# A change to a kernel

A Trainium2 kernel in Tile. Each change is traced through the code before it is run; then its result is given, and at the end why.

## The inputs

From the reference program:

~~~python
kernel_name = 'mk_adj_ffn_d1_adj_512_3b07e3'
def setup_inputs(seed: int = 0):
    np.random.seed(seed)
    _w = jnp.asarray
    def _rec_inputs():
        import jax
        import jax.numpy as jnp
        _gk = jax.random.key(seed)
        x = -0.0005207 + 1.001 * jax.random.normal(jax.random.fold_in(_gk, 1), (4096, 512), jnp.float32)
        _w = (1.0 + jnp.arange(4096, dtype=jnp.float32)) ** -0.5
        _w = _w / _w.mean()
        _pij = jnp.clip(0.00390625 * _w[:, None] * _w[None, :], 0.0, 1.0)
        _a = jax.random.uniform(jax.random.fold_in(_gk, 2), (4096, 4096)) < _pij
        _af = _a.astype(jnp.float32)
        adj = _af
        return x, adj
    x, adj = _rec_inputs()
    def _L0_gnn_setup():
        import jax, jax.numpy as jnp
        import numpy as np
        N = 4096
        INPUT_DIM = 512
        KEY_DIM = 64
        OUT_DIM = 512
        N_HEADS = 8
        IDENTITY_BIAS = 0.01
        MASK_VAL = 1e+16
        def _xavier(key, shape, gain=np.sqrt(2.0)):
            std = gain * np.sqrt(2.0 / (shape[-2] + shape[-1]))
            return jax.random.normal(key, shape, dtype=jnp.float32) * np.float32(std)
        key = jax.random.key(seed)
        kx, ka, kk, kq, kv, ko = jax.random.split(key, 6)
        node_matrix = jax.random.normal(kx, (N, INPUT_DIM), dtype=jnp.float32)
        adjacency_matrix = jax.random.bernoulli(ka, 0.01, (N, N)).astype(jnp.float32)
        Wks = _xavier(kk, (N_HEADS, INPUT_DIM, KEY_DIM))
        Wqs = _xavier(kq, (N_HEADS, INPUT_DIM, KEY_DIM))
        Wvs = _xavier(kv, (N_HEADS, INPUT_DIM, KEY_DIM))
        Wo = _xavier(ko, (N_HEADS, KEY_DIM, OUT_DIM))
        return {'node_matrix': node_matrix, 'adjacency_matrix': adjacency_matrix, 'Wks': Wks, 'Wqs': Wqs, 'Wvs': Wvs, 'Wo': Wo}
    _L0_gnn_all = _L0_gnn_setup()
    _L0_gnn_in = {k: v for k, v in _L0_gnn_all.items() if k in ('Wks', 'Wqs', 'Wvs', 'Wo', )}
    del _L0_gnn_all
    def _L0_ffn_setup():
        import jax, jax.numpy as jnp
        import numpy as np
        B, T, D = (4, 2048, 512)
        E, H, K = (8, 512, 2)
        key = jax.random.key(seed)
        ks = jax.random.split(key, 8)
        s_in = 1.0 / np.sqrt(D)
        s_h = 1.0 / np.sqrt(H)
        return {'x': jax.random.normal(ks[0], (B, T, D), dtype=jnp.float32), 'Wg': jax.random.uniform(ks[1], (D, E), jnp.float32, -s_in, s_in), 'bg': jax.random.uniform(ks[2], (E,), jnp.float32, -s_in, s_in), 'W1': jax.random.uniform(ks[3], (E, D, H), jnp.float32, -s_in, s_in), 'b1': jax.random.uniform(ks[4], (E, H), jnp.float32, -s_in, s_in), 'W2': jax.random.uniform(ks[5], (E, H, H), jnp.float32, -s_h, s_h), 'b2': jax.random.uniform(ks[6], (E, H), jnp.float32, -s_h, s_h)}
    _L0_ffn_all = _L0_ffn_setup()
    _L0_ffn_in = {k: v for k, v in _L0_ffn_all.items() if k in ('Wg', 'bg', 'W1', 'b1', 'W2', 'b2', )}
    del _L0_ffn_all
    return {
        "x": x,
        "adj": adj,
        "L0_gnn_Wks": _L0_gnn_in["Wks"],
        "L0_gnn_Wqs": _L0_gnn_in["Wqs"],
        "L0_gnn_Wvs": _L0_gnn_in["Wvs"],
        "L0_gnn_Wo": _L0_gnn_in["Wo"],
        "L0_ffn_Wg": _L0_ffn_in["Wg"],
        "L0_ffn_bg": _L0_ffn_in["bg"],
        "L0_ffn_W1": _L0_ffn_in["W1"],
        "L0_ffn_b1": _L0_ffn_in["b1"],
        "L0_ffn_W2": _L0_ffn_in["W2"],
        "L0_ffn_b2": _L0_ffn_in["b2"],
    }
~~~

## The kernel

This version passes the check below. Parts that the changes do not touch are left out, as marked.

~~~python
import math
from contextlib import ExitStack
import concourse.bass as bass
import concourse.tile as tile
from concourse import mybir
from concourse.bass import ts
from concourse.masks import make_identity
from concourse._compat import with_exitstack
F32 = mybir.dt.float32
BF16 = mybir.dt.bfloat16
I32 = mybir.dt.int32
AF = mybir.ActivationFunctionType
ALU = mybir.AluOpType
AX = mybir.AxisListType
PSUM = bass.MemoryType.PSUM
DRAM = bass.MemoryType.DRAM
P = 128
EPS = 1e-5
IDENTITY_BIAS = 0.01
MASK_VAL = 1e16
LISTED = [
    28, 20, 18, 16, 15, 14, 13, 13, 12, 12, 11, 11, 11, 10, 10, 10,
    10, 10, 9, 9, 9, 9, 9, 9, 9, 8, 8, 8, 8, 8, 8, 8,
]
@with_exitstack
def kernel_body(
    ctx: ExitStack,
    tc: tile.TileContext,
    x: bass.AP,
    adj: bass.AP,
    adjT: bass.AP,
    Wks: bass.AP,
    Wqs: bass.AP,
    Wvs: bass.AP,
    Wo: bass.AP,
    Wg: bass.AP,
    bg: bass.AP,
    W1: bass.AP,
    b1: bass.AP,
    W2: bass.AP,
    b2: bass.AP,
    out: bass.AP,
):
    nc = tc.nc
    N, D = x.shape
    H, KD = Wo.shape[0], Wo.shape[1]
    E, _, HID = W1.shape
    DC = D // P
    HC = HID // P
    NT = N // P
    TB = 512
    NTB = N // TB
    TPB = TB // P
    NP = H * KD // P
    KV = 2 * H * KD
    SP, PE = mybir.EngineType.SP, mybir.EngineType.PE
    DIAG = math.exp(IDENTITY_BIAS)
    LOW, HIGH = 1e-25, 1e37
    R = N + P
    NB = (2 * N + E * (P - 1)) // P
    W = D + 4
    listed = [min(n, NT) for n in LISTED]
    at = [sum(listed[:i]) for i in range(NT + 1)]
    const = ctx.enter_context(tc.tile_pool(name="const", bufs=1))
    dram = ctx.enter_context(tc.tile_pool(name="dram", bufs=1, space=DRAM))
    qT_d = dram.tile([P, NP, N], F32, name="qT_d")
    kT_d = dram.tile([P, NP, N], F32, name="kT_d")
    kv_d = dram.tile([N + 1, KV], F32, name="kv_d")
    xs_d = dram.tile([E * R + P, W], F32, name="xs_d")
    adjT_rows = adjT.rearrange("i k q -> (i k) q")
    ident = const.tile([P, P], F32, name="ident")
    make_identity(nc, ident)
    ones = const.tile([P, P], BF16, name="ones")
    nc.vector.memset(ones, 1.0)
    below = const.tile([P, P], BF16, name="below")
# ... lines 76 to 79 left out
    number = const.tile([P, 1], F32, name="number")
    nc.gpsimd.iota(number, pattern=[[0, 1]], base=0, channel_multiplier=1,
                   allow_small_or_imprecise_dtypes=True)
    key_of = const.tile([P, at[NT]], I32, name="key_of")
    mask_of = const.tile([P, at[NT]], I32, name="mask_of")
    longer = const.tile([P, NT], F32, name="longer")
    fine = const.tile([P, NT, 2], F32, name="fine")
    wo = const.tile([P, NP, D], F32, name="wo")
    Q4 = P // 4
    wg = const.tile([P, DC, Q4], F32, name="wg")
    nc.vector.memset(wg, 0.0)
    bg_sb = const.tile([P, E], F32, name="bg_sb")
    gather4 = const.tile([P, E], F32, name="gather4")
# ... lines 93 to 95 left out
    start_e = const.tile([P, E], F32, name="start_e")
    nc.gpsimd.iota(start_e, pattern=[[R, E]], base=0, channel_multiplier=0,
                   allow_small_or_imprecise_dtypes=True)
    before = const.tile([P, E, E], F32, name="before")
# ... lines 100 to 102 left out
    kth = const.tile([P, 2, E], F32, name="kth")
    nc.vector.memset(kth[:, 0], 0.0)
    nc.vector.memset(kth[:, 1], 1.0)
    ids = const.tile([P, NT], F32, name="ids")
    nc.gpsimd.iota(ids, pattern=[[P, NT]], base=0, channel_multiplier=1,
                   allow_small_or_imprecise_dtypes=True)
    count = const.tile([P, E], BF16, name="count")
    nc.vector.memset(count, 0.0)
    nth = const.tile([P, NB], F32, name="nth")
    nc.gpsimd.iota(nth, pattern=[[1, NB]], base=0, channel_multiplier=0,
                   allow_small_or_imprecise_dtypes=True)
    full = const.tile([P, NT], F32, name="full")
    nc.gpsimd.iota(full, pattern=[[P, NT]], base=0, channel_multiplier=0,
                   allow_small_or_imprecise_dtypes=True)
    first = const.tile([P, NB], F32, name="first")
    table = const.tile([1, 2 * NB + E], I32, name="table")
    redo = const.tile([1, 1], I32, name="redo")
    def mean_var(pool, mv, xin, name):
        stats = pool.tile([P, nc.vector.BN_STATS_DIM], F32, tag="stats", name=f"stats_{name}")
        nc.vector.bn_stats(stats, xin)
        nc.vector.bn_aggr(mv[:, :2], stats)
    def inverse_root(mv):
        m, v, r, t = (mv[:, :, j] for j in range(4))
        nc.vector.tensor_scalar_add(v, v, EPS)
        nc.vector.tensor_scalar(
            r.bitcast(I32), v.bitcast(I32), -0.5, float(0x5F3759DF), op0=ALU.mult, op1=ALU.add
        )
        for _ in range(3):
            nc.vector.scalar_tensor_tensor(t, r, -0.5, r, op0=ALU.mult, op1=ALU.mult)
            nc.vector.tensor_mul(t, t, v)
            nc.vector.scalar_tensor_tensor(r, t, 1.5, r, op0=ALU.add, op1=ALU.mult)
        nc.vector.scalar_tensor_tensor(t, m, -1.0, r, op0=ALU.mult, op1=ALU.mult)
    def normalize(dst, xin, mv):
        nc.scalar.activation(dst, xin, AF.Identity, bias=mv[:, 3:4], scale=mv[:, 2:3])
    def transposed(psum, dst, src, name, tag="pt"):
        pt = psum.tile([P, DC, P], F32, tag=tag, name=f"pt_{name}")
        for c in range(DC):
            nc.tensor.transpose(pt[:, c, :], src[:, ts(c, P)], ident)
        nc.scalar.copy(dst, pt)
    C = N // P
    G = 4
    NX = C + 3
    CHUNK = 14
    with tc.tile_pool(name="adjT", bufs=3) as ap, tc.tile_pool(
        name="wqkv", bufs=1
    ) as wp, tc.tile_pool(name="p1", bufs=3) as work, tc.tile_pool(
        name="p1b", bufs=2
    ) as block, tc.tile_pool(name="lists", bufs=2) as lp, tc.tile_pool(
        name="ps1t", bufs=2, space=PSUM
    ) as ps_t, tc.tile_pool(name="ps1", bufs=3, space=PSUM) as ps, tc.tile_pool(
        name="ps1a", bufs=1, space=PSUM
    ) as ps_a, tc.tile_pool(
        name="ps1l", bufs=2, space=PSUM
    ) as ps_l, tc.manual_schedule():
        w = {n: wp.tile([P, DC, H * KD], F32, name=f"w{n}") for n in "kvq"}
        xts = {}
        def load_x(i):
            xts[i] = work.tile([P, D], F32, tag="xt", bufs=6, name=f"xt_{i}")
            nc.sync.dma_start(out=xts[i], in_=x[ts(i, P), :])
        for i in range(TPB):
            load_x(i)
        for n, src, queue in (("k", Wks, nc.scalar), ("v", Wvs, nc.scalar), ("q", Wqs, nc.sync)):
            for c in range(DC):
                queue.dma_start(out=w[n][:, c], in_=src[ts(c, P), :])
        nc.sync.dma_start(
            out=wo, in_=Wo.rearrange("h k o -> (h k) o").rearrange("(c p) o -> p c o", p=P)
        )
        nc.sync.dma_start(out=wg[:, :, :E], in_=Wg.rearrange("(c p) e -> p c e", p=P))
        nc.sync.dma_start(out=bg_sb, in_=bg.partition_broadcast(P))
        one_f = lp.tile([P, NT], F32, bufs=1, name="one_f")
        nc.vector.memset(one_f, 1.0)
        step = lp.tile([P, P], BF16, bufs=1, name="step")
# ... lines 175 to 178 left out
        other = lp.tile([P, NT], F32, bufs=1, name="other")
        part = lp.tile([P, NT], F32, bufs=1, name="part")
# ... lines 181 to 188 left out
        slots = lp.tile([P, max(listed) * P], F32, bufs=1, name="slots")
        nc.gpsimd.iota(slots, pattern=[[1, max(listed) * P]], base=0, channel_multiplier=0,
                       allow_small_or_imprecise_dtypes=True)
        slot_of = lp.tile([P, NT], F32, bufs=1, name="slot_of")
        nc.gpsimd.iota(slot_of, pattern=[[P, NT]], base=P, channel_multiplier=1,
                       allow_small_or_imprecise_dtypes=True)
        room = lp.tile([P, NT], F32, bufs=1, name="room")
        for i in range(NT):
            nc.gpsimd.memset(room[:, i : i + 1], float(listed[i] * P))
        again_c = lp.tile([P, G, C], F32, bufs=1, name="again_c")
        zero = lp.tile([1, KV], F32, bufs=1, name="zero")
        def list_constants():
            nc.vector.tensor_sub(step, ident, step)
            nc.vector.tensor_mul(other, other, part)
            nc.vector.tensor_scalar(other, other, -1.0, 1.0, op0=ALU.mult, op1=ALU.add)
            nc.vector.memset(again_c, 1.0)
            nc.vector.memset(again_c[:, :, 0:1], 0.0)
            nc.vector.memset(zero, 0.0)
            nc.sync.dma_start(out=kv_d[N : N + 1, :], in_=zero)
        adj_in, flags, base, row_x, started, rows_of = {}, {}, {}, {}, {}, {}
        def load_adj(i):
            adj_in[i] = ap.tile([P, C, P], F32, tag="a", name=f"adjT_{i}")
            nc.sync.dma_start(out=adj_in[i], in_=adjT[i, :N].rearrange("(p c) q -> p c q", c=C))
        def neighbours(i):
            g, j = divmod(i, G)
            if j == 0:
                flags[g] = lp.tile([P, G, C], F32, tag="flags", name=f"flags_{g}")
            nc.vector.tensor_reduce(flags[g][:, j, :], adj_in.pop(i), axis=AX.X, op=ALU.max)
        def count_1(g):
            f = flags.pop(g)
            nc.vector.tensor_mul(
                f, f, other[:, ts(g, G)].unsqueeze(2).to_broadcast([P, G, C])
            )
            upto = lp.tile([P, G, C], F32, tag="upto", name=f"upto_{g}")
# ... lines 223 to 226 left out
            x_g = lp.tile([P, G, NX], BF16, tag="x", name=f"x_{g}")
            nc.vector.tensor_copy(x_g[:, :, :C], upto)
            row_x[g] = x_g
        def count_2(g):
            x_g = row_x[g]
            pb = ps_a.tile([P, 2, G], F32, tag="a", name=f"pb_{g}")
            nc.tensor.matmul(pb[:, 0], below, x_g[:, :, C - 1], start=True, stop=True)
            nc.tensor.matmul(pb[:, 1], ones, x_g[:, :, C - 1], start=True, stop=True)
            base[g] = pb
        def count_3(g):
            x_g, pb = row_x[g], base[g]
            b = lp.tile([P, G], F32, tag="base", name=f"base_{g}")
            nc.vector.tensor_copy(b, pb[:, 0])
            nc.vector.tensor_tensor(longer[:, ts(g, G)], pb[:, 1], room[:, ts(g, G)], op=ALU.is_gt)
            most = lp.tile([P, G, NT], F32, tag="most", name=f"most_{g}")
            nc.vector.tensor_tensor(
# ... lines 243 to 245 left out
            hi = lp.tile([P, G], F32, tag="hi", name=f"hi_{g}")
            nc.vector.tensor_reduce(hi, most, axis=AX.X, op=ALU.add)
            lo = lp.tile([P, G], F32, tag="lo", name=f"lo_{g}")
# ... lines 249 to 253 left out
        def steps(g):
            pd = ps_a.tile([P, G, NX], F32, tag="a", name=f"pd_{g}")
            nc.tensor.matmul(pd, step, row_x[g], start=True, stop=True)
            x_g = lp.tile([P, G, NX], BF16, tag="dx", name=f"dx_{g}")
            nc.scalar.copy(x_g, pd)
            row_x[g] = x_g
        def begun(i):
            g, j = divmod(i, G)
            n = listed[i] * P
            started[i] = lp.tile([P, n], BF16, tag="started", name=f"started_{i}")
            nc.gpsimd.tensor_scalar(
                started[i], slots[:, :n], base[g][:, j : j + 1], None, op0=ALU.is_ge
            )
        def chunks(i):
            return [(t0, min(CHUNK, listed[i] - t0)) for t0 in range(0, listed[i], CHUNK)]
        def list_rows(i, k):
            g, j = divmod(i, G)
            t0, m = chunks(i)[k]
            pr = ps_l.tile([P, CHUNK, NX], F32, tag="l", name=f"pr_{i}_{t0}")
            for t in range(m):
                nc.tensor.matmul(
                    pr[:, t, :], started[i][:, ts(t0 + t, P)], row_x[g][:, j, :],
                    start=True, stop=True,
                )
            rows_of[i, k] = pr
        def list_keys(i, k):
            t0, m = chunks(i)[k]
            pr = rows_of.pop((i, k))
            within = lp.tile([P, m], F32, tag="within", name=f"within_{i}_{t0}")
            nc.vector.scalar_tensor_tensor(
# ... lines 284 to 287 left out
            past = lp.tile([P, m, C], F32, tag="past", name=f"past_{i}_{t0}")
# ... lines 289 to 292 left out
            key = lp.tile([P, m], F32, tag="key", name=f"key_{i}_{t0}")
# ... lines 294 to 301 left out
        def tokens_1(i):
            b, t = divmod(i, TPB)
            if t == 0:
                mvs[b] = block.tile([P, TPB, 4], F32, tag="mv", name=f"mv_{b}")
            mean_var(work, mvs[b][:, t], xts[i], f"a{i}")
            if b == 0 and t == 0:
                inverse_root(mvs[b][:, :1])
            elif t == TPB - 1:
                inverse_root(mvs[b][:, int(b == 0) :])
        def tokens_2(i):
            b, t = divmod(i, TPB)
            xns[i] = work.tile([P, D], F32, tag="xn", name=f"xn_{i}")
            normalize(xns[i], xts.pop(i), mvs[b][:, t])
        def tokens_3(i):
            b, t = divmod(i, TPB)
            if t == 0:
                xTs[b] = block.tile([P, DC, TB], F32, tag="xT", name=f"xT_{b}")
            transposed(ps_t, xTs[b][:, :, ts(t, P)], xns.pop(i), f"a{i}")
        def lists_at(g, s):
            def rows(i):
                for k in range(len(chunks(i))):
                    list_rows(i, k)
                    if k:
                        list_keys(i, k - 1)
            def keys(i):
                list_keys(i, len(chunks(i)) - 1)
            i = g * G
            if s == 0:
                count_1(g)
                return [lambda: count_2(g)]
            if s == 1:
                count_3(g)
                begun(i)
                return [lambda: steps(g)]
            if s == 2:
                begun(i + 1)
                return []
            if s == 3:
                return [lambda: rows(i)]
            if s == 4:
                keys(i)
                begun(i + 2)
                return [lambda: rows(i + 1)]
            if s == 5:
                keys(i + 1)
                begun(i + 3)
                return [lambda: rows(i + 2)]
            if s == 6:
                keys(i + 2)
                return [lambda: rows(i + 3)]
            keys(i + 3)
            return []
        def project_kv(b, t):
            i = b * TPB + t
            row = work.tile([P, 2, H * KD], F32, tag="kv", name=f"kv_{i}")
            for s, n in enumerate("kv"):
                pv = ps.tile([P, H * KD], F32, tag="mm", name=f"p{n}_{i}")
                for c in range(DC):
                    nc.tensor.matmul(
                        pv, xTs[b][:, c, ts(t, P)], w[n][:, c, :],
                        start=(c == 0), stop=(c == DC - 1),
                    )
                nc.scalar.copy(row[:, s], pv)
            nc.sync.dma_start(out=kv_d[ts(i, P), :], in_=row.rearrange("p s d -> p (s d)"))
        def project_q(b, p, qT):
            pq = ps.tile([P, TB], F32, tag="mm", name=f"pq_{b}_{p}")
            for c in range(DC):
                nc.tensor.matmul(
                    pq, w["q"][:, c, ts(p, P)], xTs[b][:, c, :],
                    start=(c == 0), stop=(c == DC - 1),
                )
            nc.scalar.mul(qT[:, p, :], pq, KD ** -0.5)
# ... lines 374 to 386 left out
        for u in range(8 * NTB + 1):
# ... lines 388 to 395 left out
            if b < NTB:
# ... lines 397 to 405 left out
                else:
                    if s == 4:
                        qT = block.tile([P, NP, TB], F32, tag="qT", name=f"qT_{b}")
                    project_q(b, s - 4, qT)
                    if s == 7:
                        nc.sync.dma_start(out=qT_d[:, :, ts(b, TB)], in_=qT)
                if b + 1 < NTB and s >= 4:
                    tokens_3(nxt + s - 4)
            if u - 2 in load_at:
                neighbours(load_at[u - 2])
            for f in due:
                f()
    def gate_0(pt, row):
        for c in range(DC):
            nc.tensor.transpose(pt[:, c, :], row[:, ts(c, P)], ident)
    def gate_1(i, xT, psum, tag):
        pg = psum.tile([P, P], F32, tag=tag, name=f"pg_{i}")
        for c in range(DC):
            nc.tensor.matmul(
                pg[c * Q4 : (c + 1) * Q4], wg[:, c, :], xT[:, c, :], start=True, stop=True,
                tile_position=(0, c * Q4),
            )
        return pg
    def gate_2(i, pg, pool):
        l4 = pool.tile([P, P], F32, tag="l4", name=f"l4_{i}")
        nc.scalar.copy(l4, pg)
        return l4
    def gate_3(i, l4, psum, tag):
        pl = psum.tile([P, E], F32, tag=tag, name=f"pl_{i}")
        nc.tensor.matmul(pl, l4, gather4, start=True, stop=True)
        return pl
    def route_1(m, l, pool, name):
        own = l.unsqueeze(3).to_broadcast([P, m, E, E])
        other = l.unsqueeze(2).to_broadcast([P, m, E, E])
        ahead = pool.tile([P, m, E, E], F32, tag="ahead", name=f"ahead_{name}")
        nc.vector.tensor_tensor(ahead, other, own, op=ALU.is_gt)
        same = pool.tile([P, m, E, E], F32, tag="same", name=f"same_{name}")
        nc.vector.tensor_tensor(same, other, own, op=ALU.is_equal)
        nc.vector.tensor_mul(same, same, before.unsqueeze(1).to_broadcast([P, m, E, E]))
        nc.vector.tensor_add(ahead, ahead, same)
        rank = pool.tile([P, m, E], F32, tag="rank", name=f"rank_{name}")
        nc.vector.tensor_reduce(rank, ahead, axis=AX.X, op=ALU.add)
        chosen = pool.tile([P, m, E], BF16, tag="chosen", name=f"chosen_{name}")
        nc.vector.tensor_single_scalar(chosen, rank, 2.0, op=ALU.is_lt)
        counts = pool.tile([P, m, E], BF16, tag="counts", name=f"counts_{name}")
        nc.vector.tensor_copy(counts, count.unsqueeze(1).to_broadcast([P, m, E]))
        if m > 1:
            more = pool.tile([P, E], F32, tag="chosen_m", name=f"chosen_m_{name}")
# ... lines 454 to 460 left out
    def route_2(m, chosen, counts, psum, tag, name):
        pp = psum.tile([P, m, E], F32, tag=tag, name=f"pp_{name}")
        nc.tensor.matmul(pp, below, chosen, start=True, stop=False)
        for j in range(m - 1):
            nc.tensor.matmul(
                pp[:, j + 1 :], ones,
                chosen[:, j].unsqueeze(1).to_broadcast([P, m - 1 - j, E]),
                start=False, stop=False,
            )
        nc.tensor.matmul(pp, ones, counts, start=False, stop=True)
        return pp
    def route_3(m, l, rank, pp, rows, pool, name):
        place = pool.tile([P, m, E], F32, tag="place", name=f"place_{name}")
        nc.vector.tensor_add(place, pp, start_e.unsqueeze(1).to_broadcast([P, m, E]))
        is_k = pool.tile([P, m, 2, E], F32, tag="is_k", name=f"is_k_{name}")
        nc.vector.tensor_tensor(
            is_k, rank.unsqueeze(2).to_broadcast([P, m, 2, E]),
            kth.unsqueeze(1).to_broadcast([P, m, 2, E]), op=ALU.is_equal,
        )
        part = pool.tile([P, m, 2, E], F32, tag="part", name=f"part_{name}")
        top = pool.tile([P, m, 2], F32, tag="top", name=f"top_{name}")
        nc.vector.tensor_mul(part, is_k, l.unsqueeze(2).to_broadcast([P, m, 2, E]))
        nc.vector.tensor_reduce(top, part, axis=AX.X, op=ALU.add)
        slot = pool.tile([P, m, 2], F32, tag="slot", name=f"slot_{name}")
        nc.vector.tensor_mul(is_k, is_k, place.unsqueeze(2).to_broadcast([P, m, 2, E]))
        nc.vector.tensor_reduce(slot, is_k, axis=AX.X, op=ALU.add)
        slot_i = pool.tile([P, m, 2], I32, tag="slot_i", name=f"slot_i_{name}")
        nc.vector.tensor_copy(slot_i, slot)
        less = pool.tile([P, m], F32, tag="less", name=f"less_{name}")
        nc.vector.tensor_sub(less, top[:, :, 1], top[:, :, 0])
        nc.scalar.activation(less, less, AF.Exp)
        more = pool.tile([P, m], F32, tag="more", name=f"more_{name}")
        nc.vector.tensor_scalar_add(more, less, 1.0)
        nc.vector.reciprocal(more, more)
        nc.vector.tensor_mul(rows[:, :, D + 1], less, more)
        nc.vector.tensor_sub(rows[:, :, D + 2], more, rows[:, :, D + 1])
        nc.vector.tensor_copy(rows[:, :, D + 3], slot[:, :, 0])
        return slot_i
    scatters = []
    def route_4(rows, slot_i, j, k):
        s = nc.gpsimd.indirect_dma_start(
            out=xs_d, out_offset=bass.IndirectOffsetOnAxis(ap=slot_i[:, j, k : k + 1], axis=0),
            in_=rows[:, j, :], in_offset=None,
        )
        for t in scatters:
            tc.declare_no_dep(s.ins, t.ins, reason="other rows")
        scatters.append(s)
    why = "computed from counts that sum to 2 N"
    def finish_routing(pool, psum, blank):
        pn = psum.tile([P, E], F32, name="pn")
        nc.tensor.matmul(pn, ones, count, start=True, stop=True)
        many = pool.tile([P, E], F32, name="many")
        nc.vector.tensor_copy(many, pn)
        more = pool.tile([P, E, NT], F32, name="more")
# ... lines 515 to 518 left out
        tiles_e = pool.tile([P, E], F32, name="tiles_e")
        nc.vector.tensor_reduce(tiles_e, more, axis=AX.X, op=ALU.add)
        none = pool.tile([P, E], F32, name="none")
        nc.vector.memset(none, 0.0)
        upto = pool.tile([P, E], F32, name="upto_e")
# ... lines 524 to 526 left out
        past = pool.tile([P, NB, E], F32, name="past_e")
# ... lines 528 to 531 left out
        expert = pool.tile([P, NB], F32, name="expert")
# ... lines 533 to 546 left out
        nc.vector.tensor_add(first, first, number.to_broadcast([P, NB]))
        nc.sync.dma_start(out=xs_d[E * R : E * R + P, :], in_=blank)
        for e in range(E):
            last = nc.values_load(
                table[:, 2 * NB + e : 2 * NB + e + 1], engines=(SP,), min_val=e * R,
                max_val=e * R + N, skip_runtime_bounds_check_because=why,
            )
            s = nc.sync.dma_start(out=xs_d[bass.ds(last, P), :], in_=blank)
            for t in scatters:
                tc.declare_no_dep(s.ins, t.ins, reason="other rows")
            scatters.append(s)
    w1_cm = tc.tile_pool(name="w1", bufs=1)
    w1p = w1_cm.__enter__()
    w1 = w1p.tile([P, E, DC, HID], F32, name="w1")
    blank = w1p.tile([P, W], F32, name="blank")
    nc.vector.memset(blank, 0.0)
    nc.gpsimd.iota(blank[:, D : D + 1].bitcast(I32), pattern=[[0, 1]], base=N,
                   channel_multiplier=1)
    nc.sync.dma_start(out=out[N : N + P, :], in_=blank[:, :D])
    AHEAD = 9
    GROUPS = [4] * (NT // 4 - 1) + [2, 1, 1]
    with tc.tile_pool(name="kv", bufs=AHEAD + 1) as kvp, tc.tile_pool(
        name="p2", bufs=4
    ) as work, tc.tile_pool(name="p2a", bufs=2) as two, tc.tile_pool(
        name="p2o", bufs=1
    ) as single, tc.tile_pool(name="p3", bufs=2) as small, tc.tile_pool(
        name="ps_s", bufs=3, space=PSUM
    ) as ps_s, tc.tile_pool(name="ps_o", bufs=1, space=PSUM) as ps_o, tc.tile_pool(
        name="ps_k", bufs=1, space=PSUM
    ) as ps_k, tc.tile_pool(name="ps_e", bufs=2, space=PSUM) as ps_e:
        order = tc.manual_schedule()
        order.__enter__()
        ones32 = single.tile([P, Q4], F32, name="ones32")
        nc.vector.memset(ones32, 1.0)
        eye_d = single.tile([P, P], F32, name="eye_d")
        nc.vector.tensor_scalar_mul(eye_d, ident, DIAG)
        half_q = single.tile([P, 2, Q4], F32, name="half_q")
        nc.vector.memset(half_q, 0.0)
        spread = single.tile([P, NP, P], F32, name="spread")
        nc.vector.memset(spread, 0.0)
        for j in range(2):
            nc.vector.memset(half_q[:, j, j * Q4 // 2 : (j + 1) * Q4 // 2], 1.0)
        for p in range(NP):
            u, j = divmod(p, 2)
            for r in range(2):
                row = (2 * u + r) * Q4 + j * Q4 // 2
                nc.vector.tensor_copy(
                    spread[:, p, r * KD : (r + 1) * KD],
                    ident[:, row : row + 1].to_broadcast([P, KD]),
                )
        q_in, x_in, kv, mask, kT, es, po, acc = {}, {}, {}, {}, {}, {}, {}, {}
        items = [(i, c) for i in range(NT) for c in range(-1, listed[i])]
        group_of, groups = {}, []
        for m in GROUPS:
            i0 = sum(GROUPS[: len(groups)])
            groups.append((i0, m))
            for i in range(i0, i0 + m):
                group_of[i] = len(groups) - 1
        def load_q(i):
            q_in[i] = two.tile([P, NP, P], F32, tag="q", name=f"q_{i}")
            nc.sync.dma_start(out=q_in[i], in_=qT_d[:, :, ts(i, P)])
        def load_x(i):
            x_in[i] = two.tile([P, D], F32, tag="xt", name=f"xr_{i}")
            nc.sync.dma_start(out=x_in[i], in_=x[ts(i, P), :])
        def fetch(n):
            i, c = items[n]
            kv[n] = kvp.tile([P, KV], F32, tag="kv", name=f"kv_{i}_{c}")
            mask[n] = kvp.tile([P, P], F32, tag="mask", name=f"mask_{i}_{c}")
            if c < 0:
                nc.sync.dma_start(out=kv[n], in_=kv_d[ts(i, P), :])
                nc.sync.dma_start(out=mask[n], in_=adjT[i, ts(i, P), :])
                return
            s = slice(at[i] + c, at[i] + c + 1)
            for to, src, of in ((kv[n], kv_d, key_of), (mask[n], adjT_rows, mask_of)):
                nc.gpsimd.indirect_dma_start(
                    out=to, out_offset=None, in_=src,
                    in_offset=bass.IndirectOffsetOnAxis(ap=of[:, s], axis=0),
                )
                if waiting:
                    waiting.pop(0)()
        waiting = []
        def turn(n):
            kT[n] = work.tile([P, NP, P], F32, tag="kT", bufs=3, name=f"kT_{n}")
            pk = ps_k.tile([P, 2, TB], F32, tag="k", name=f"pk_{n}")
            for p in range(NP):
                for r in range(2):
                    half = slice(r * KD, (r + 1) * KD)
                    nc.tensor.transpose(
                        pk[:, r, ts(p, KD)], kv[n][half, ts(p, P)], ident[half, half]
                    )
            nc.scalar.copy(
                kT[n].rearrange("k p (r j) -> k r p j", r=2),
                pk[:, :, : NP * KD].rearrange("k r (p j) -> k r p j", p=NP),
            )
        def scores(n):
            i, c = items[n]
            s = [ps_s.tile([P, NP, P], F32, tag="s", name=f"s{r}_{i}_{c}") for r in range(2)]
            k = kT.pop(n)
            for p in range(NP):
                for r in range(2):
                    rows = slice(r * KD, (r + 1) * KD)
                    nc.tensor.matmul(
                        s[r][:, p, :], k[rows, p, :], q_in[i][rows, p, :],
                        start=True, stop=True,
                    )
            if c < 0:
                e = two.tile([P, 2 * NP, P], F32, tag="acc", name=f"acc_{i}")
                acc[i] = e
            else:
                e = work.tile([P, 2 * NP, P], F32, tag="e", name=f"e_{i}_{c}")
            for r in range(2):
                nc.scalar.activation(e[:, r * NP : (r + 1) * NP], s[r], AF.Exp)
            es[n] = e
        def masked(n):
            e, m = es[n], mask.pop(n)
            if items[n][1] < 0:
                nc.vector.tensor_max(m, m, eye_d)
            nc.vector.tensor_mul(e, e, m.unsqueeze(1).to_broadcast([P, 2 * NP, P]))
        def values(n):
            i, c = items[n]
            e = es.pop(n)
            if c < 0:
                po[i] = ps_o.tile([P, NP, P], F32, tag="o", name=f"po_{i}")
            v = kv.pop(n)[:, H * KD :]
            for p in range(NP):
                for r in range(2):
                    h = 2 * p + r
                    nc.tensor.matmul(
                        po[i][r * KD : (r + 1) * KD, p, :], v[:, ts(h, KD)], e[:, r * NP + p, :],
                        start=(c < 0 and p == 0), stop=(c == listed[i] - 1),
                        skip_group_check=True,
                    )
            if c >= 0:
                nc.vector.tensor_add(acc[i], acc[i], e)
        osb, sums, rinv, rb, py, mv, row, lg, x2T, l4 = ({} for _ in range(10))
        ranks, slots_i = {}, {}
        LAST = 6
        jobs = []
        first_of_step = []
        def piece(i, k):
            g = group_of[i]
            i0, m = groups[g]
            j = i - i0
            if k == 1:
                sums[i] = ps_e.tile([P, P], F32, tag="e", name=f"sums_{i}")
                a = acc.pop(i)
                for t in range(2):
                    for q in range(4):
                        u, r = divmod(q, 2)
                        nc.tensor.matmul(
                            sums[i][q * Q4 : (q + 1) * Q4], half_q[:, t],
                            a[:, r * NP + 2 * u + t, :], start=(t == 0), stop=(t == 1),
                            tile_position=(0, q * Q4), skip_group_check=True,
                        )
            if k == 2:
                rinv[i] = single.tile([P, P], F32, tag="rinv", name=f"rinv_{i}")
                nc.vector.reciprocal(rinv[i], sums[i])
                test = single.tile([P, P], F32, tag="test", name=f"test_{i}")
                nc.scalar.activation(test, sums.pop(i), AF.Copy, accum_out=fine[:, i, 0:1])
                load_x(i)
            if k == 3:
                rb[i] = ps_e.tile([P, NP, P], F32, tag="e", name=f"rb_{i}")
                for p in range(NP):
                    nc.tensor.matmul(rb[i][:, p], spread[:, p], rinv[i], start=True, stop=True)
                test = single.tile([P, P], F32, tag="test", name=f"test2_{i}")
                nc.scalar.activation(test, rinv.pop(i), AF.Copy, accum_out=fine[:, i, 1:2])
            if k == 4:
                nc.vector.tensor_mul(osb[i], osb[i], rb.pop(i))
            if k == 5:
                py[i] = ps_e.tile([P, D], F32, tag="e", name=f"py_{i}")
                o = osb.pop(i)
                for p in range(NP):
                    nc.tensor.matmul(
                        py[i], o[:, p, :], wo[:, p, :], start=(p == 0), stop=(p == NP - 1)
                    )
            if k == 6:
                if j == 0:
                    row[g] = small.tile([P, m, W], F32, tag="rows", name=f"rows_{g}")
                    lg[g] = small.tile([P, m, E], F32, tag="l", name=f"l_{g}")
                    mv[g] = small.tile([P, m, 4], F32, tag="mv", name=f"mv_{g}")
                    nc.vector.tensor_copy(
                        row[g][:, :, D].bitcast(I32), ids[:, i0 : i0 + m]
                    )
                y = row[g][:, j, :D] if m > 1 else x_in[i]
                nc.vector.tensor_add(y, x_in[i], py.pop(i))
                nc.sync.dma_start(out=out[ts(i, P), :], in_=y)
                mean_var(small, mv[g][:, j], y, f"b{i}")
                if j == m - 1:
                    jobs.extend(route(g))
                if m > 1:
                    x_in.pop(i)
        def route(g):
            i0, m = groups[g]
            def norm(j):
                y = row[g][:, j, :D]
                normalize(y, y if m > 1 else x_in.pop(i0), mv[g][:, j])
            def start():
                inverse_root(mv[g])
                return lambda: norm(0)
            def turn_x(j):
                pt = ps_e.tile([P, DC, P], F32, tag="e", name=f"pt_b{i0 + j}")
                gate_0(pt, row[g][:, j, :D])
                def then():
                    x2T[j] = single.tile([P, DC, P], F32, tag="x2T", name=f"x2T_{i0 + j}")
                    nc.scalar.copy(x2T[j], pt)
                return then
            def product(j):
                pg = gate_1(i0 + j, x2T.pop(j), ps_e, "e")
                def then():
                    l4[j] = gate_2(i0 + j, pg, single)
                return then
            def logits(j):
                pl = gate_3(i0 + j, l4.pop(j), ps_e, "e")
                def then():
                    nc.vector.tensor_add(lg[g][:, j], pl, bg_sb)
                    if j + 1 < m:
                        norm(j + 1)
                return then
            def rank():
                ranks[g] = route_1(m, lg[g], small, f"{g}")
            def place():
                r, chosen, counts = ranks.pop(g)
                pp = route_2(m, chosen, counts, ps_e, "e", f"{g}")
                def then():
                    slots_i[g] = route_3(m, lg.pop(g), r, pp, row[g], small, f"{g}")
                    for t in range(m):
                        for s in range(2):
                            waiting.append(lambda t=t, s=s: route_4(row[g], slots_i[g], t, s))
                return then
            todo = [start]
            for j in range(m):
                todo += [lambda j=j: turn_x(j), lambda j=j: product(j), lambda j=j: logits(j)]
            return todo + [rank, place]
        left = []
        def begin():
            while first_of_step:
                first_of_step.pop(0)()
        def later(n):
            busy = False
            for n0, i in left:
                piece(i, n - n0)
                busy = busy or n - n0 in (1, 3, 5)
            if jobs and not busy:
                then = jobs.pop(0)()
                if then:
                    first_of_step.append(then)
        load_q(0)
        for n in range(AHEAD):
            fetch(n)
        for n in range(3):
            turn(n)
        for n in range(2):
            scores(n)
            masked(n)
        loads = list(range(E))
        for n, (i, c) in enumerate(items):
            begin()
            if n + AHEAD < len(items):
                fetch(n + AHEAD)
            if c == 2 and i + 1 < NT:
                load_q(i + 1)
            if n >= 60 and n % 20 == 0 and loads:
                e = loads.pop(0)
                nc.sync.dma_start(out=w1[:, e], in_=W1[e].rearrange("(c p) f -> p c f", p=P))
            if c < 0 and i:
                osb[i - 1] = single.tile([P, NP, P], F32, tag="o", bufs=2, name=f"o_{i - 1}")
                nc.scalar.copy(osb[i - 1], po.pop(i - 1))
            if n + 3 < len(items):
                turn(n + 3)
            if n + 2 < len(items):
                scores(n + 2)
            values(n)
            later(n)
            if n + 2 < len(items):
                masked(n + 2)
            if c == listed[i] - 1:
                left.append((n, i))
        order.__exit__(None, None, None)
        osb[NT - 1] = single.tile([P, NP, P], F32, tag="o", bufs=2, name=f"o_{NT - 1}")
        nc.scalar.copy(osb[NT - 1], po.pop(NT - 1))
        n = len(items)
        while n <= len(items) + LAST or jobs or first_of_step:
            begin()
            later(n)
            while waiting:
                waiting.pop(0)()
            n += 1
        bad = small.tile([P, NT, 3], F32, name="bad")
        nc.vector.tensor_single_scalar(bad[:, :, 0], fine[:, :, 0], HIGH, op=ALU.is_lt)
        nc.vector.tensor_single_scalar(bad[:, :, 1], fine[:, :, 1], 1.0 / LOW, op=ALU.is_lt)
        nc.vector.tensor_single_scalar(bad[:, :, 2], longer, 0.5, op=ALU.is_lt)
        least = small.tile([P, 1], F32, name="least")
        nc.vector.tensor_reduce(least, bad, axis=AX.XY, op=ALU.min)
        nc.vector.tensor_single_scalar(least, least, 0.5, op=ALU.is_lt)
        pf = ps_e.tile([P, 1], F32, tag="e", name="pf")
        nc.tensor.matmul(pf[:1], least, ones32[:, :1], start=True, stop=True)
        nc.vector.tensor_copy(redo, pf[:1])
    w2_cm = tc.tile_pool(name="w2", bufs=1)
    w2p = w2_cm.__enter__()
    w2 = w2p.tile([P, E, HC, D], F32, name="w2")
    for e in range(E):
        nc.scalar.dma_start(out=w2[:, e], in_=W2[e].rearrange("(c p) f -> p c f", p=P))
    with tc.tile_pool(name="end", bufs=1) as pool, tc.tile_pool(
        name="ps_end", bufs=1, space=PSUM
    ) as psum:
        finish_routing(pool, psum, blank)
    again = nc.values_load(
        redo, min_val=0, max_val=P, skip_runtime_bounds_check_because="counts partitions"
    )
    with tc.If(again > 0):
        with tc.tile_pool(name="g0", bufs=1) as one, tc.tile_pool(
            name="g0t", bufs=1, space=PSUM
        ) as ps_t, tc.For_i(0, N, P) as t0:
            k = one.tile([P, D], F32, name="gkr")
            nc.sync.dma_start(out=k, in_=kv_d[bass.ds(t0, P), : H * KD])
            kt = one.tile([P, NP, P], F32, name="gkT")
            transposed(ps_t, kt, k, "gk")
            nc.sync.dma_start(out=kT_d[:, :, bass.ds(t0, P)], in_=kt)
        v_d = kv_d[:N, H * KD :].rearrange("(c p) d -> p c d", p=P)
        with tc.tile_pool(name="g1", bufs=1) as one, tc.tile_pool(
            name="g2", bufs=2
        ) as work, tc.tile_pool(name="gs", bufs=2, space=PSUM) as ps_s, tc.tile_pool(
            name="gt", bufs=2, space=PSUM
        ) as ps_t, tc.tile_pool(name="go", bufs=1, space=PSUM) as ps_o, tc.tile_pool(
            name="ge", bufs=1, space=PSUM
        ) as ps_e, tc.For_i(0, N, P) as t0:
            q = one.tile([P, NP, P], F32, name="gq")
            nc.sync.dma_start(out=q, in_=qT_d[:, :, bass.ds(t0, P)])
            xt = one.tile([P, D], F32, name="gx")
            nc.sync.dma_start(out=xt, in_=x[bass.ds(t0, P), :])
            po = ps_o.tile([P, H, KD], F32, name="gpo")
            rinv = one.tile([P, H], F32, name="grinv")
            for h in range(H):
                pr, r0 = divmod(h * KD, P)
                s = one.tile([P, N], F32, tag="gs", name=f"gs_{h}")
                nc.sync.dma_start(out=s, in_=adj[bass.ds(t0, P), :])
                d = s[:, bass.ds(t0, P)]
                nc.vector.tensor_max(d, d, ident)
# ... lines 885 to 889 left out
                for j in range(N // TB):
                    k = work.tile([P, TB], F32, tag="gk", name=f"gk_{h}_{j}")
                    nc.sync.dma_start(out=k, in_=kT_d[:, pr, ts(j, TB)])
                    pss = ps_s.tile([P, TB], F32, tag="s", name=f"gps_{h}_{j}")
                    nc.tensor.matmul(
# ... lines 895 to 897 left out
                    new = work.tile([P, 1], F32, tag=f"top{j}", name=f"gtop_{h}_{j}")
                    nc.vector.tensor_tensor_reduce(
                        out=s[:, ts(j, TB)], in0=pss, in1=s[:, ts(j, TB)], scale=1.0,
                        scalar=-3.0e38 if top is None else top,
                        op0=ALU.add, op1=ALU.max, accum_out=new,
                    )
                    top = new
                neg = work.tile([P, 1], F32, tag="neg", name=f"gneg_{h}")
                nc.vector.tensor_scalar_mul(neg, top, -1.0)
                total = work.tile([P, 1], F32, tag="total", name=f"gtotal_{h}")
                nc.scalar.activation(s, s, AF.Exp, bias=neg, accum_out=total)
                nc.vector.reciprocal(rinv[:, h : h + 1], total)
                for g in range(NT // TPB):
                    vh = work.tile([P, TPB, KD], F32, tag="gv", name=f"gv_{h}_{g}")
                    nc.sync.dma_start(out=vh, in_=v_d[:, ts(g, TPB), ts(h, KD)])
                    pt = ps_t.tile([P, TPB, P], F32, tag="t", name=f"gpt_{h}_{g}")
                    for j in range(TPB):
                        nc.tensor.transpose(pt[:, j, :], s[:, ts(g * TPB + j, P)], ident)
                    sT = work.tile([P, TPB, P], F32, tag="sT", name=f"gsT_{h}_{g}")
                    nc.vector.tensor_copy(sT, pt)
# ... lines 918 to 923 left out
            o = one.tile([P, H, KD], F32, name="go")
            nc.vector.tensor_mul(o, po, rinv.unsqueeze(2).to_broadcast([P, H, KD]))
            oT = one.tile([P, NP, P], F32, name="goT")
            transposed(ps_e, oT, o.rearrange("p h k -> p (h k)"), "go")
            py = ps_e.tile([P, D], F32, tag="y", name="gpy")
# ... lines 929 to 932 left out
            nc.vector.tensor_add(xt, xt, py)
            nc.sync.dma_start(out=out[bass.ds(t0, P), :], in_=xt)
        nc.vector.memset(count, 0.0)
        scatters.clear()
        with tc.tile_pool(name="g3", bufs=1) as one, tc.tile_pool(
            name="g3p", bufs=1, space=PSUM
        ) as psum:
            now = one.tile([P, 1], F32, name="gnow")
            nc.vector.tensor_copy(now, number)
            with tc.For_i(0, N, P) as t0:
                xt = one.tile([P, D], F32, name="gx2")
                nc.sync.dma_start(out=xt, in_=out[bass.ds(t0, P), :])
                rows = one.tile([P, 1, W], F32, name="grows")
                nc.vector.tensor_copy(rows[:, :, D].bitcast(I32), now)
                nc.vector.tensor_scalar_add(now, now, float(P))
                m = one.tile([P, 1, 4], F32, name="gmv")
# ... lines 949 to 951 left out
                xT = one.tile([P, DC, P], F32, name="gx2T")
                transposed(psum, xT, rows[:, 0, :D], "g", "a")
                lg4 = gate_2("g", gate_1("g", xT, psum, "b"), one)
                l = one.tile([P, 1, E], F32, name="gl")
# ... lines 956 to 959 left out
                for k in range(2):
                    scatters.clear()
                    route_4(rows, slot_i, 0, k)
            scatters.clear()
        with tc.tile_pool(name="g4", bufs=1) as pool, tc.tile_pool(
# ... lines 965 to 967 left out
    with tc.tile_pool(name="p4", bufs=2) as work, tc.tile_pool(
        name="ps_x", bufs=2, space=PSUM
    ) as ps_x, tc.tile_pool(name="ps_h", bufs=2, space=PSUM) as ps_h, tc.tile_pool(
        name="ps_t", bufs=2, space=PSUM
    ) as ps_t, tc.tile_pool(name="ps_y", bufs=2, space=PSUM) as ps_y:
        rows, es, xTs, bs, hs, hTs = {}, {}, {}, {}, {}, {}
        def fetch(b):
            e = nc.values_load(
                table[:, b : b + 1], engines=(SP, PE), min_val=0, max_val=E - 1,
                skip_runtime_bounds_check_because=why,
            )
            f = nc.values_load(
                table[:, NB + b : NB + b + 1], engines=(SP,), min_val=0, max_val=E * R,
                skip_runtime_bounds_check_because=why,
            )
            r = work.tile([P, W], F32, tag="row", bufs=5, name=f"r_{b}")
            nc.sync.dma_start(out=r, in_=xs_d[bass.ds(f, P), :])
            bb = work.tile([P, 2, D], F32, tag="bb", bufs=4, name=f"bb_{b}")
            nc.sync.dma_start(out=bb[:, 0], in_=b1[bass.ds(e, 1), :].partition_broadcast(P))
            nc.sync.dma_start(out=bb[:, 1], in_=b2[bass.ds(e, 1), :].partition_broadcast(P))
            rows[b], es[b], bs[b] = r, e, bb
        def turn(b):
            xT = work.tile([P, DC, P], F32, tag="xT", name=f"xT4_{b}")
            transposed(ps_x, xT, rows[b], f"e{b}")
            xTs[b] = xT
        def hidden(b):
            ph = ps_h.tile([P, HID], F32, tag="h", name=f"ph_{b}")
            for c in range(DC):
                nc.tensor.matmul(
                    ph, xTs[b][:, c, :], w1[:, bass.ds(es[b], 1), c, :],
                    start=(c == 0), stop=(c == DC - 1),
                )
            h = work.tile([P, HID], F32, tag="h", name=f"h_{b}")
            nc.vector.tensor_add(h, ph, bs[b][:, 0])
            nc.scalar.activation(h, h, AF.Gelu)
            hs[b] = h
        def turn_hidden(b):
            pt = ps_t.tile([P, HC, P], F32, tag="t", name=f"pht_{b}")
            for c in range(HC):
                nc.tensor.transpose(pt[:, c, :], hs[b][:, ts(c, P)], ident)
            hT = work.tile([P, HC, P], F32, tag="hT", name=f"hT_{b}")
            nc.vector.tensor_copy(hT, pt)
            hTs[b] = hT
        def second(b):
            r = rows[b]
            gate = work.tile([P, 2], F32, tag="gate", name=f"gate_{b}")
# ... lines 1014 to 1020 left out
            py = ps_y.tile([P, D], F32, tag="y", name=f"py_{b}")
# ... lines 1022 to 1026 left out
            y = work.tile([P, D], F32, tag="y", bufs=3, name=f"y_{b}")
# ... lines 1028 to 1052 left out
_INS = [
# ... lines 1054 to 1056 left out
SPARE = 128
_OUTS = [((4096 + SPARE, 512), "float32")]
def kernel(**inputs):
# ... lines 1060 to 1071 left out
    for name in _INS:
        a = _np.ascontiguousarray(inputs[name])
        arrays[f"in_{name}_dram"] = a
        args.append(
            nc.dram_tensor(
# ... lines 1077 to 1079 left out
    for i, (shape, dtype) in enumerate(_OUTS):
        dt = _mybir.dt.from_np(_np.dtype(dtype))
        args.append(nc.dram_tensor(f"out_{i}_dram", shape, dt, kind="ExternalOutput").ap())
# ... lines 1083 to 1087 left out
~~~

## The check

Each version is built for the chip and then run in the instruction-level simulator with its race detector on. The run must end, and the outputs must be finite and agree with the reference within bounds. A version can fail by a data race, a semaphore race, a deadlock, NaN or inf, wrong values, a read of memory that it has not written, or a refusal by the build. The simulator fills memory that was never written with NaN and refuses most reads of bytes that still belong to an earlier tile. Tile gives a tile its slot at its first write; tiles of one tag take their slots in the order in which the code first writes them, while other ready work may be reordered; a deadlock over slots is found when the kernel is built. The race detector takes semaphore waits and drains, with what follows from them, as order. Queue order serves between TensorE's matmuls and transposes, except in the row-tile case below; on another engine it does not order a compute instruction's write after an earlier compute instruction's read, whatever the distance. It also counts as data races, when nothing orders them, two engines on one PSUM bank and 32-partition quadrant, reads included; two matmuls from different row tiles of one tiling mode into one bank and quadrant; and two Pool instructions in which different Q7 cores both read or both write the same 16 partitions, the cores being counted from each operand's start partition. A wait on an engine's compute instruction covers its earlier compute instructions. Most reads of SBUF or PSUM bytes last written under another tensor's name are refused, padding included.

## Change 1, to the kernel above

~~~diff
--- before.py
+++ after.py
@@ -18,10 +18,7 @@
 EPS = 1e-5
 IDENTITY_BIAS = 0.01
 MASK_VAL = 1e16
-LISTED = [
-    28, 20, 18, 16, 15, 14, 13, 13, 12, 12, 11, 11, 11, 10, 10, 10,
-    10, 10, 9, 9, 9, 9, 9, 9, 9, 8, 8, 8, 8, 8, 8, 8,
-]
+LISTED = [8]*32
 @with_exitstack
 def kernel_body(
     ctx: ExitStack,
@@ -622,8 +619,8 @@
                     out=to, out_offset=None, in_=src,
                     in_offset=bass.IndirectOffsetOnAxis(ap=of[:, s], axis=0),
                 )
-                if waiting:
-                    waiting.pop(0)()
+            if waiting and n % 4 == 0:
+                waiting.pop(0)()
         waiting = []
         def turn(n):
             kT[n] = work.tile([P, NP, P], F32, tag="kT", bufs=3, name=f"kT_{n}")
@@ -798,16 +795,16 @@
         for n in range(2):
             scores(n)
             masked(n)
-        loads = list(range(E))
+        loads = [(e, c) for e in range(E) for c in range(DC)]
         for n, (i, c) in enumerate(items):
             begin()
             if n + AHEAD < len(items):
                 fetch(n + AHEAD)
             if c == 2 and i + 1 < NT:
                 load_q(i + 1)
-            if n >= 60 and n % 20 == 0 and loads:
-                e = loads.pop(0)
-                nc.sync.dma_start(out=w1[:, e], in_=W1[e].rearrange("(c p) f -> p c f", p=P))
+            if n >= 60 and n % 8 == 0 and loads:
+                e, d = loads.pop(0)
+                nc.sync.dma_start(out=w1[:, e, d], in_=W1[e, ts(d, P), :])
             if c < 0 and i:
                 osb[i - 1] = single.tile([P, NP, P], F32, tag="o", bufs=2, name=f"o_{i - 1}")
                 nc.scalar.copy(osb[i - 1], po.pop(i - 1))
~~~

### Trace

1. The diff, hunk by hunk.
 - `LISTED = [8]*32`: changes `listed`, `at`, the widths of `key_of` and `mask_of` (at[NT] = 256), `slots` (1024 wide), `started`, `room`, and the length of `items`.
 - `fetch`: the pop of `waiting` moves out of the two-gather loop and gains `n % 4 == 0`. It touches the time at which `route_4` reads `rows` and `slot_i` (pool `small`, bufs=2).
 - `loads`: becomes 32 pairs (e, c).
 - The W1 load: trigger `n % 8 == 0`, destination `w1[:, e, d]`, source `W1[e, ts(d, P), :]`.

2. Item count. `items` holds, for each i, c = -1..7, so 9 per block and 288 in all. Item n has i = n // 9, and c < 0 exactly where n % 9 == 0. Block i ends at n = 9i + 8. The earlier list sums to 363, so it gave 395 items.

3. Do the shorter lists break the list builder? Every `chunks(i)` is now `[(0, 8)]`, since 8 < CHUNK = 14. `rows(i)` makes one `pr`, and `keys(i)` consumes it a stage later, as before for blocks of at most 14. `slots[:, :n]` is 1024 of 1024. The key arithmetic in list_keys is left out and is not guessed at. Nothing printed fails here.

4. Are the keys lost by the short lists wrong values? Block 0 was given 28 tiles and now has 8. `longer[...] = pb[:, 1] > room`, with room = 1024, becomes 1 for the long blocks. `bad[:, :, 2]` is then 0, `least` becomes 1, `redo` > 0, and `tc.If(again > 0)` recomputes all rows densely, clears `count` and scatters again. That path is slow, but it is meant to give the full answer, so this hunk alone is no value fault on the printed lines.

5. W1 loads. Legality: `w1[:, e, d]` is [128, 512] and `W1[e, ts(d, P), :]` is [128, 512]; row d*128+p goes to partition p, chunk d, matching `(c p) f -> p c f`. Are all 32 issued? The trips are n = 64, 72, ..., 280 (n = 60 is not a multiple of 8, and 288 is outside). That is (280 - 64)/8 + 1 = 28. The pairs 28..31 are (7, 0)..(7, 3), and no printed line between the loop and `order.__exit__` drains `loads`. So `w1[:, 7]` is never written. `hidden` reads `w1[:, bass.ds(es[b], 1), c, :]`, and expert 7 will own blocks unless routing starves it. That is a run-time read of bytes w1 never wrote.

6. Pop of `waiting`: when does group g fill it? With four-block groups, take steps relative to 36g. The group's last block ends at step 35; `piece` k = 6 at step 41 extends `jobs` by `[start]`, 4 × 3 and `[rank, place]`, which is 15. A job is taken only when no piece has k in (1, 3, 5). Those are steps with n mod 9 in {0, 2, 4}. The jobs therefore run at 41, 42, 43, 44, 46, 48, 50, 51, 52, 53, 55, 57, 59, 60, 61. `place` is at 61, and its `then` runs from `begin()` at 62 and appends 8 scatters.

7. When are they popped? `fetch(n + AHEAD)` tests its own index N = n + 9. The early `return` for c < 0 precedes the new test, so N must be a multiple of 4 and not of 9. After step 62 the candidates are N = 72 (72 % 9 == 0, skipped), then 76, 80, 84, 88, 92, 96, 100, 104. The loop steps are 67, 71, 75, 79, 83, 87, 91, 95. Before the change each gather popped one, so group 0's 8 scatters left within four or five fetches.

8. Does a later tile need those rows' slot earlier? `row[g] = small.tile([P, m, W], F32, tag="rows")` lives in `small`, bufs=2, so `row[g+2]` takes the slot of `row[g]`. Its first write is `tensor_copy(row[g][:, :, D].bitcast(I32), ...)` in `piece` at k = 6, j = 0 of group g+2. Block 4(g+2) ends at 72 + 8 = 80, so that write is at step 86. At that point 5 of the 8 scatters of `row[g]` have been coded; those at steps 87, 91 and 95 come later. For g = 0 this is `row[2]` at step 86.

9. Can the three late scatters still run while Vector waits at step 86? All this is inside `tc.manual_schedule()`, taken as code order per engine. The scatter at step 87 follows `fetch(96)`, whose kv slot (bufs = 10) is that of item 86; `values(86)` is coded before `later(86)`, and its `masked(86)` was at step 84. So that one can go.
 The next scatter, at N = 100, stands on Pool behind the gather of `fetch(98)` at step 89. That gather needs the slot of `kv[88]`, released by `values(88)`. `values(88)` reads `es[88]` after `masked(88)`, a Vector multiply coded at step 86 after `later(86)`, so behind the waiting `row[2]` write.
 The cycle closes: Vector's `row[2]` write waits for the scatters at N = 100 and 104; Pool's scatter waits behind `fetch(98)`; that waits for `values(88)`; that waits for `masked(88)`, behind the `row[2]` write.

10. Was this free before? With two pops per listed fetch the eight scatters were coded from about step 62 to 66, well before the rewrite of the slot, and blocks were longer besides. The cycle comes from the pairing of 9-item blocks with one pop per four fetches.

11. Other tags of `small`. `slot_i[g+2]` is first written at step 134, after step 95, so it is free. `l` of group g is last read in `route_3` at 62, before 86. `mv` is last read by `norm(3)`, before 62. Only `rows` is caught.

12. Order of the scatters against the blank writes: both go through `declare_no_dep`, and any leftovers in `waiting` are flushed in the closing `while`. Nothing new fails there.

13. Weighing. Two faults stand. The `rows` slot cycle is found when the kernel is built, before anything runs; it rests on Vector and Pool keeping code order under the manual schedule. If work could be moved past the blocked write, the kernel would reach the last phase and read `w1[:, 7]`, never loaded because 28 of 32 chunks are issued; those bytes come from earlier pools or are NaN. The build-time cycle is met first, so the forecast is a deadlock, with the unwritten read as the second candidate.

Verdict before the run: it deadlocks (chance of passing: 2 in 100).

### Result

The version deadlocked.

~~~text
DeadlockException: Deadlock detected!
Tile rows_2_6725 (needed by I-6728, InstTensorCopy from kernel.py::724) is waiting for a slot of tag 'rows' of pool 'p3' (bufs=2); all of that tag's slots are held by rows_0_3231, rows_1_4928.
Tile pt_b6_6783 (needed by I-6784, InstMatmult from kernel.py::417) is waiting for a slot of tag 'e' of pool 'ps_e' (bufs=2); all of that tag's slots are held by pl_5_6734, py_8_6678.
Tile kv_10_7_6842 (needed by I-6846, InstDMACopy from kernel.py::618) is waiting for a slot of tag 'kv' of pool 'kv' (bufs=10); all of that tag's slots are held by kv_10_-1_6429, kv_10_0_6478, kv_10_1_6533, kv_10_2_6585, kv_10_3_6637, kv_10_4_6684, kv_10_5_6739, kv_10_6_6791, kv_9_6_6329, kv_9_7_6382.
If the tiles on a line above must be live at the same time, raise bufs= for their tag or give some of them another tag.
  line 1080, in kernel: with _tile.TileContext(nc) as tc:
~~~

## Trying a fix

Step 9 names this cycle: `rows_2` wants the slot of `rows_0` while `kv_10_7`, item 98, waits for a slot; `n % 4` leaves three scatters late. `n % 2` codes all eight by step 79. Step 5's missing four W1 chunks need `n % 7`: steps 63 to 280 make 32.

~~~diff
--- before.py
+++ after.py
@@ -620,5 +620,5 @@
                     in_offset=bass.IndirectOffsetOnAxis(ap=of[:, s], axis=0),
                 )
-            if waiting and n % 4 == 0:
+            if waiting and n % 2 == 0:
                 waiting.pop(0)()
         waiting = []
@@ -803,5 +803,5 @@
             if c == 2 and i + 1 < NT:
                 load_q(i + 1)
-            if n >= 60 and n % 8 == 0 and loads:
+            if n >= 60 and n % 7 == 0 and loads:
                 e, d = loads.pop(0)
                 nc.sync.dma_start(out=w1[:, e, d], in_=W1[e, ts(d, P), :])
~~~

Group 0's scatters follow fetches 74 to 88, steps 65 to 79, before the `rows_2` write at 86, and later groups repeat this every 36 steps. Group 6's eight are coded after the loop, but no gather then stands before them on Pool. All 32 W1 chunks are issued. The main risk is LISTED: eight tiles are likely too few for block 0, so the result rests on the dense path under `tc.If(again > 0)`, with lines left out. Chance of passing: 62 in 100.

The patched version passed the check.

The run confirms both hunks together; neither ran alone, nor did anything run on a chip. The patch cures the deadlock, giving up the one-in-four pace for one in two. Draining `waiting` before `row[g]` is created should serve too by the same count. "no gather then stands before them" is false: fetch 287, step 278, precedes group 6's scatters, but item 277 has freed its slot. Those scatters are coded after the `rows_8` write of step 284, and this is harmless because nothing ahead of them on Pool waits for that write. The pass does not show whether the dense path ran.

## Why change 1 failed

The rule comes from the message and the check: a tile takes its slot at its first write, and the slot frees only when its readers have gone. A reader coded later must therefore not stand, on its own queue, behind work that waits for that write. Before the change each gather popped one closure, so group 0's eight scatters left within four listed fetches, well before the slot was written again.

On a chip. The build stops while the instructions are being ordered, so no program exists and nothing reaches a chip.

The trace in hindsight. Steps 7 to 9 decided it, and they hold: they set the pace of the scatters against the rewrite two groups later.

Step 10 is false in "coded from about step 62 to 66", which fits 9-item blocks. With the passing list group 0 has 29+21+19+17 = 86 items, ends at step 85, and `jobs` is filled at step 91. Step 12 overlooks the blank write to `xs_d[E * R : E * R + P, :]`, which has no `declare_no_dep`; the change does not touch it.

The message agrees with step 13's reliance on code order. Step 5's fault, 28 of 32 chunks issued, rests on the count alone: no run got past the deadlock with it in place, and the patched version no longer has it. Step 4 expected the short lists to cost no values, and the pass agrees.

To carry over. When deferred readers of a double-buffered tile are issued at a slower rate, count the steps until the last is coded, skipped trips included, against the step that first writes the next tile of that slot, here two groups later. A reader coded after that write closes a cycle only if it, or something ahead of it on its own queue, waits, directly or through other engines, for that write.
